# A change to a kernel

A Trainium2 kernel in raw Bass. Each change is traced through the code before it is run; then its result is given, and at the end why.

## The inputs

From the reference program:

~~~python
kernel_name = 'mk_adaln_d1_jaxref_r8_9ac680'
_drawn_inputs = setup_inputs
def setup_inputs(seed: int=0):
    np.random.seed(seed)
    _w = jnp.asarray
    def _L0_attn_setup():
        import jax, jax.numpy as jnp
        import numpy as np
        B, S, D = (1, 512, 128)
        H, W = (16, 64)
        HD = D // H
        key = jax.random.key(seed)
        k1, k2, k3 = jax.random.split(key, 3)
        x = jax.random.normal(k1, (B, S, D), dtype=jnp.float32)
        w_qkv = jax.random.normal(k2, (D, 3 * D), dtype=jnp.float32) * 0.02
        w_out = jax.random.normal(k3, (D, D), dtype=jnp.float32) * 0.02
        return {'x': x, 'w_qkv': w_qkv, 'w_out': w_out}
    _L0_attn_in = _L0_attn_setup()
    def _L0_ffn_setup():
        import jax, jax.numpy as jnp
        import numpy as np
        DIM = 128
        HID = 352
        E = 8
        TOPK = 2
        B, S = (4, 128)
        key = jax.random.key(seed)
        k_x, k_g, k1, k2, k3 = jax.random.split(key, 5)
        scale_d = 1.0 / np.sqrt(DIM)
        scale_h = 1.0 / np.sqrt(HID)
        return {'x': jax.random.normal(k_x, (B, S, DIM), dtype=jnp.float32), 'Wg': jax.random.normal(k_g, (E, DIM), dtype=jnp.float32) * scale_d, 'W1': jax.random.normal(k1, (E, HID, DIM), dtype=jnp.float32) * scale_d, 'W3': jax.random.normal(k3, (E, HID, DIM), dtype=jnp.float32) * scale_d, 'W2': jax.random.normal(k2, (E, DIM, HID), dtype=jnp.float32) * scale_h}
    _L0_ffn_in = _L0_ffn_setup()
    _L0_c = _w((lambda *s: np.random.randn(*s).astype(np.float32) * 0.05)(8, 128))
    _L0_wmod = _w((lambda *s: np.random.randn(*s).astype(np.float32) * 0.05)(128, 6 * 128) * 128 ** (-0.5))
    _d = {'L0_attn_x': _L0_attn_in['x'], 'L0_attn_w_qkv': _L0_attn_in['w_qkv'], 'L0_attn_w_out': _L0_attn_in['w_out'], 'L0_ffn_Wg': _L0_ffn_in['Wg'], 'L0_ffn_W1': _L0_ffn_in['W1'], 'L0_ffn_W3': _L0_ffn_in['W3'], 'L0_ffn_W2': _L0_ffn_in['W2'], 'L0_c': _L0_c, 'L0_wmod': _L0_wmod}
    _x0 = _d['L0_attn_x']
    _d['L0_attn_x'] = jax.random.normal(jax.random.fold_in(jax.random.key(seed), 1), (8, 256, 128), dtype=_x0.dtype)
    del _x0
    return _d
def setup_inputs(seed=0):
    import zlib
    import numpy as np
    out = dict(_drawn_inputs(seed))
    spreads = {}
    factors = {'L0_attn_w_qkv': 8.0, 'L0_attn_w_out': 8.0}
    for name, (base, spread) in spreads.items():
        noise = np.random.default_rng([zlib.crc32(name.encode()), seed]).standard_normal(out[name].shape)
        drawn = base * np.exp(spread * noise) if base else spread * noise
        out[name] = jnp.asarray(drawn.astype(out[name].dtype))
    for name, factor in factors.items():
        out[name] = (out[name] * factor).astype(out[name].dtype)
    return out
~~~

## The kernel

This version passes the check below. Parts that the changes do not touch are left out, as marked.

~~~python
from contextlib import ExitStack
import concourse.bass as bass
from concourse import mybir
F32 = mybir.dt.float32
BF16 = mybir.dt.bfloat16
I32 = mybir.dt.int32
U32 = mybir.dt.uint32
ALU = mybir.AluOpType
ACT = mybir.ActivationFunctionType
AX_X = mybir.AxisListType.X
P = 128
B, S, D = 8, 256, 128
H, W = 16, 64
HD = D // H
E, TOPK, HID = 8, 2, 352
EPS = 1e-5
NT = B * S // P
TOKENS = B * S
# ... lines 19 to 22 left out
N_EARLY = (COUNTED * TOPK * S - E * (P - 1)) // P
# ... lines 24 to 30 left out
WE = 2 * HID + KT * D
LANE = 40
WIN = W + S
# ... lines 34 to 40 stand in the diff
def _columns(table, names):
    at = 0
    for name, n in names:
        table[name] = (at, at + n)
        at += n
    return at
N_CF = _columns(CF, [("ident", P), ("headmask", H), ("iota8", E), ("base8", E), ("tokid", 2 * NT),
# ... lines 48 to 54 stand in the diff
    mod_rows = nc.dram_tensor("mod_rows", [B, 4 * D], F32, kind="Internal").ap()
    with ExitStack() as ctx:
        def sb(name, shape, dt=F32):
            return ctx.enter_context(nc.sbuf_tensor(name, shape, dt))
        def sem(name):
            return ctx.enter_context(nc.semaphore(name))
        pairs = [ctx.enter_context(nc.psum_tensor(f"pair{i}", [P, 1024], F32)) for i in range(4)]
        bank = [pairs[i // 2][:, (i % 2) * 512:(i % 2) * 512 + 512] for i in range(8)]
        X, Y, Z = pairs[0], pairs[1], pairs[2]
        Z0, Z1, M0, M1 = bank[4], bank[5], bank[6], bank[7]
        S_BANKS = (bank[0], bank[1], bank[2], bank[3])
        F_BANKS = (bank[0], bank[1], bank[4], bank[5])
        XT_BANK, H1_BANK, H3_BANK = bank[2], (bank[3], bank[0]), (bank[7], bank[1])
# ... lines 68 to 70 left out
        cb_sb = sb("cb_sb", [P, CB_USED], BF16)
        ct_sb = sb("ct_sb", [P, B])
        wqkv_sb = sb("wqkv_sb", [P, 3 * D])
# ... lines 74 to 79 stand in the diff
        idle = sb("idle", [P, 512], BF16)
        mod_t = sb("mod_t", [P, 2 * B])
        mod_s = sb("mod_s", [B, 4 * D])
        mod_a = sb("mod_a", [B, 2, D])
# ... lines 84 to 97 stand in the diff
        k_sb = [sb(f"k_sb{i}", [P, WIN]) for i in range(2)]
        v_lane = [sb(f"v_lane{i}", [P, 4 * H, LANE]) for i in range(2)]
        nd = sb("nd", [P, 4, 4, 32])
# ... lines 101 to 107 stand in the diff
        stats2 = sb("stats2", [P, 2, 6])
        mv2 = sb("mv2", [P, 2, 2])
        veps2 = sb("veps2", [P, 2])
# ... lines 111 to 159 left out
            return cr_sb[:, a:z]
        def cb_(name):
            a, z = CB[name]
# ... lines 163 to 175 stand in the diff
            return x_all[:, t, :]
        ld_c = sem("ld_c")
        ld_x0 = sem("ld_x0")
# ... lines 179 to 181 left out
        ld_b = sem("ld_b")
# ... lines 183 to 190 left out
        mod_t_ready = sem("mod_t_ready")
        mod_mm = sem("mod_mm")
        mod_done = sem("mod_done")
# ... lines 194 to 200 stand in the diff
        rest_ready = sem("rest_ready")
        nd_ready = sem("nd_ready")
        t_done = sem("t_done")
        negt_ready = sem("negt_ready")
# ... lines 205 to 214 left out
        qk_done = sem("qk_done")
# ... lines 216 to 220 left out
        kz_done = sem("kz_done")
        v_done = sem("v_done")
        v_copied = sem("v_copied")
        rt_done = sem("rt_done")
        sums_inverted = sem("sums_inverted")
# ... lines 226 to 229 left out
        y_done = sem("y_done")
        x2_ready = sem("x2_ready")
# ... lines 232 to 241 left out
        sc8_ready = sem("sc8_ready")
        top8_ready = sem("top8_ready")
        ix8_ready = sem("ix8_ready")
        hot1_ready = sem("hot1_ready")
        hot_ready = sem("hot_ready")
        hot2_ready = sem("hot2_ready")
        prefix_done = sem("prefix_done")
        junk_ready = sem("junk_ready")
# ... lines 250 to 285 left out
        def finish_part(eng, i):
            part = slice(PART * i, PART * i + PART)
            gb = mod(i, 3).unsqueeze(1).to_broadcast([P, PART, D])
# ... lines 289 to 317 left out
        def _(sp):
            xv = x.rearrange("b (a p) d -> p (b a) d", p=P)
            sp.dma_start(x_all[:, 0:4, :], xv[:, 0:4, :]).then_inc(ld_x0, 16)
            sp.dma_start(ct_sb[:, :], c_t).then_inc(ld_c, 16)
            sp.dma_start(wmod_sb[:, 0:2 * D], wmod[:, 0:2 * D]).then_inc(ld_c, 16)
            sp.dma_start(cf_sb[:, :], cf).then_inc(ld_f, 16)
# ... lines 324 to 329 stand in the diff
                sp.dma_start(wout_sb[64 * r:64 * r + 64, :], wv[r]).then_inc(ld_o, 16)
            sp.dma_start(wg_sb[:, :], wg_t).then_inc(ld_o, 16)
            sp.dma_start(cr_sb[:, :], cr).then_inc(ld_o, 16)
            sp.wait_ge(mod_done, 1)
            sp.dma_start(mod_rows, mod_s[:, :]).then_inc(mod_out, 16)
            sp.wait_ge(mod_out, 16)
            sp.dma_start(mod_bc[:, :], mod_rows.rearrange("b n -> (b n)").partition_broadcast(P)).then_inc(mod_in, 16)
            sp.dma_start(we_sb[:, :], we).then_inc(ld_e, 16)
            def load(s, r):
                if after(s, 4):
                    sp.wait_ge(xt_done, s - 3)
                    sp.wait_ge(ix_ready, s - 3)
                row = sp.value_load(table[0:1, bass.ds(s, 1)], min_val=0, max_val=N_ROWS - P)
                sp.dma_start(xt_in[r][:, :], routed[bass.ds(row, P), :]).then_inc(xt_loaded[r], 16)
            sp.wait_ge(table_ready, 1)
            for r in range(2):
                sp.wait_ge(scattered[r], 16 + 64 * ((COUNTED + 1 - r) // 2))
            for s in range(N_EARLY - 1):
                load(s, s % 4)
            sp.wait_ge(ends_ready, 1)
            sp_pads = [e for e in range(E) if e not in ACT_PADS]
            for e in sp_pads:
                pad(sp, e, padded[0])
            load(N_EARLY - 1, (N_EARLY - 1) % 4)
            sp.wait_ge(table_ready, 2)
            sp.wait_ge(padded[0], 16 * len(sp_pads))
            sp.wait_ge(padded[1], 16 * len(ACT_PADS))
            for r in scattered:
                sp.wait_ge(r, 16 + 64 * (B // 2))
            n_fours = late_fours(sp)
            with sp.Fori(N_EARLY // 4, n_fours + N_EARLY // 4) as k:
                for r in range(4):
                    load(k * 4 + r, r)
            for r in range(4):
                sp.wait_ge(y_out[r], n_fours * 16 + 4 * N_EARLY)
            rv = ranked.rearrange("(t p k) d -> p t (k d)", k=TOPK, p=P)
            for i in range(PARTS):
                part = slice(PART * i, PART * (i + 1))
                sp.dma_start(fin_y[:, part, :, :].rearrange("p t k d -> p t (k d)"),
                             rv[:, part, :]).then_inc(fin_in[i], 16)
            ov = out.rearrange("b (a p) d -> p (b a) d", p=P)
            for i in range(PARTS):
                part = slice(PART * i, PART * (i + 1))
                sp.wait_ge(part_done[i], 1)
                sp.dma_start(ov[:, part, :], fin_b[:, part, :]).then_inc(fin_out, 16)
            sp.wait_ge(fin_out, 16 * PARTS)
        @block.tensor
        def _(pe):
            mm = pe.matmul
            def warm_up(n):
                for _ in range(n):
                    mm(bank[2], idle[:, 0:P], idle[:, :], start=True, stop=True)
            def norm_t(b, m):
                pe.wait_ge(normed_ready, b + 1)
                pe.transpose(m[:, 0:P], normed[:, 0, :], ident)
# ... lines 385 to 395 stand in the diff
                b, pair = g // 2, g % 2
                par = b % 2
                if g >= 2:
# ... lines 399 to 411 stand in the diff
                elif pair == 0:
                    pe.wait_ge(k_copied, b + 1)
                    pe.wait_ge(km_pool, b)
# ... lines 415 to 421 stand in the diff
            def neg_max_t(g):
                pe.wait_ge(nd_ready, g + 1)
                for quad in range(4):
                    last = mm(M1[:, quad * P:quad * P + P], nd_high[:, quad, :, :, 1].rearrange("p j i -> p (j i)"), ident_b, start=True, stop=True)
                last.then_inc(t_done, 1)
            def scores_t(g):
                b, pair = g // 2, g % 2
                par = b % 2
                pe.wait_ge(negt_ready, g + 1)
# ... lines 431 to 442 left out
                for j in range(4):
                    mm(F_BANKS[j], group(ones_b, j), group(negt, j), start=True, stop=False, skip_group_check=True)
                for a in range(2):
                    c = 2 * pair + a
                    for j in range(4):
# ... lines 448 to 458 stand in the diff
                par = b % 2
                pe.wait_ge(exp_z, g + 1)
                pe.wait_ge(v_copied, b + 1)
                for quad in range(4):
                    for a in range(2):
                        c = 2 * pair + a
                        at = (quad // 2) * P + a * W
                        low = HD * (1 - quad % 2)
                        for j in range(4):
                            last = mm(group(Z0, j)[:, at:at + W], v_lane[par][:, c * H + 4 * j + quad, low:low + 32],
                                      pt[:, j, quad * P + a * W:quad * P + a * W + W], start=(quad == 0 and a == 0),
                                      stop=(quad % 2 == 1), skip_group_check=True)
# ... lines 471 to 483 stand in the diff
                for p in range(2):
                    last = pe.transpose(m[:, p * P:(p + 1) * P], o_n[:, p, :], ident)
                last.then_inc(ont_done, 1)
            def out_project(e, m):
                pe.wait_ge(ont_copied, e + 1)
                pe.wait_ge(woutg_ready, e + 1)
                for p in range(2):
                    last = mm(m[:, p * D:(p + 1) * D], on_t[:, p, :], wout_g[:, :], start=True, stop=True,
                              skip_group_check=True)
                last.then_inc(y_done, 1)
            def h2_transpose(e, m):
                pe.wait_ge(h2_ready, e + 1)
# ... lines 496 to 502 stand in the diff
                    at = GATE_AT + p * E
                    last = mm(m[:, at:at + E], h2_t[:, p, :], wg_sb[:, :], start=True, stop=True,
                              skip_group_check=True)
                last.then_inc(gate_done, 1)
            def prefix(e, m):
                pe.wait_ge(hot_ready, e + 1)
                for p in range(2):
                    at = m[:, PREFIX_AT + p * E:PREFIX_AT + (p + 1) * E]
                    mm(at, cb_("before"), hot_b[:, p, :], start=True, stop=False, skip_group_check=True)
                    if p:
                        mm(at, ones_b, hot_b[:, 0, :], start=False, stop=False, skip_group_check=True)
                    last = mm(at, ones_b, hot_sum[:, :], start=False, stop=True, skip_group_check=True)
                last.then_inc(prefix_done, 1)
            def count(m):
                mm(m[:, 0:E], ones_b, hot_sum[:, :], start=True, stop=True).then_inc(count_done, 1)
            def period0(b):
                if 1 <= b < B:
                    scores(2 * b + 1)
                if b >= 2:
                    pe.wait_ge(exp_z, 2 * b)
                    h2_transpose(b - 2, Z1)
                if 1 <= b < B - 1:
# ... lines 525 to 532 stand in the diff
                if b == B - 1:
                    pe.wait_ge(rows_ready, COUNTED)
                    count(M1)
                if b + 1 < B:
# ... lines 537 to 543 stand in the diff
                    if b + 1 < B:
# ... lines 545 to 550 stand in the diff
                    pe.wait_ge(max_y, 2)
                    warm_up(WARM[3])
                if b + 1 < B:
                    scores(2 * b + 2)
                if b >= 1:
# ... lines 556 to 571 stand in the diff
                    neg_max_t(2 * b + 2)
            pe.wait_ge(idle_ready, 1)
            warm_up(WARM[0])
            pe.wait_ge(ld_c, 32)
            pe.wait_ge(silu_done, 1)
            mm(Z0[:, 0:B], wmod_sb[:, D:2 * D], silu_c[:, :], start=True, stop=True)
            mm(Z0[:, B:2 * B], wmod_sb[:, 0:D], silu_c[:, :], start=True, stop=True).then_inc(mod_t_mm, 1)
            warm_up(WARM[1])
            pe.wait_ge(ld_m, 16)
            mm(Z1[0:B, :], silu_c[:, :], wmod_sb[:, 2 * D:6 * D], start=True, stop=True).then_inc(mod_mm, 1)
            pe.wait_ge(ld_f, 16)
            norm_t(0, M0)
            warm_up(WARM[2])
# ... lines 585 to 594 stand in the diff
            project_qk(1)
            scores(1)
            pe.wait_ge(v_copied, 1)
# ... lines 598 to 609 left out
            def step(s, r, stages, aside):
                if "h" in stages:
                    n = (r + 1) % 2
                    pe.wait_ge(xt_copied, s + 2)
                    mm(H1_BANK[n][:, 0:HID], x_t[n][:, :], weights((r + 1) % 4, 0, HID), start=True,
                       stop=True).then_inc(h1_done, 1)
                    mm(H3_BANK[n][:, 0:HID], x_t[n][:, :], weights((r + 1) % 4, HID, HID), start=True,
                       stop=True).then_inc(h3_done, 1)
                aside("mid")
                if "t" in stages:
                    pe.wait_ge(gated_ready, s + 1)
                    for k in range(KT):
                        last = pe.transpose(GT_BANK[r % 2][:, k * P:(k + 1) * P],
                                            gated[r % 2][:, k * P:(k + 1) * P], ident)
                    last.then_inc(gt_done, 1)
                if "x" in stages:
# ... lines 626 to 631 left out
                    pe.transpose(XT_BANK[:, 0:P], xt_in[q][:, 0:D], ident).then_inc(xt_done, 1)
                if "y" in stages:
# ... lines 634 to 637 left out
                    for k in range(KT):
                        last = mm(Y_BANK[:, 0:D], gated_t[n][:, k * P:(k + 1) * P],
                                  weights((r - 1) % 4, 2 * HID + k * D, D), start=(k == 0), stop=(k == KT - 1))
                    last.then_inc(ye_done, 1)
                aside("end")
            def aside(i, at):
# ... lines 644 to 649 stand in the diff
                        prefix(B - 1, XT_BANK)
                        pe.wait_ge(rows_ready, B - 1)
                        pe.wait_ge(hot2_ready, B)
                        count_all(XT_BANK)
                if at == "before x":
# ... lines 655 to 658 left out
                    if i == 3:
                        pe.wait_ge(x2_ready, B)
                        pe.wait_ge(junk_ready, B - 1)
                    if i == 5:
                        pe.wait_ge(sc8_ready, B)
                    if i == 6:
                        pe.wait_ge(junk_ready, B)
                        pe.wait_ge(count_read, 2)
                if at == "end":
# ... lines 668 to 671 left out
                    if i == 2:
                        prefix(B - 2, XT_BANK)
                        out_project(B - 1, XT_BANK)
                    if i == 4:
                        h2_transpose(B - 1, XT_BANK)
            def count_all(m):
                at = m[:, 0:E]
                mm(at, ones_b, hot_sum[:, :], start=True, stop=False, skip_group_check=True)
                mm(at, ones_b, hot_2[:, :], start=False, stop=True, skip_group_check=True).then_inc(count_done, 1)
            over_slots(pe, step, aside)
        @block.scalar
        def _(act):
            act.wait_ge(ld_c, 32)
            act.activation(silu_c[:, :], ct_sb[:, :], ACT.Silu).then_inc(silu_done, 1)
            act.activation(warm[:, :], ct_sb[:, 0:1], ACT.Exp)
            def modulate(b, m):
# ... lines 688 to 694 stand in the diff
                act.wait_ge(qk_done, b + 1)
                if b >= 1:
                    act.wait_ge(qm_ready, b)
                    act.wait_ge(s_done, 2 * b)
                act.activation(q_sb[:, :], M0[:, 0:S], ACT.Copy, scale=float(HD) ** -0.5).then_inc(q_copied, 1)
                act.copy(k_to[:, 0:W], M0[:, S:S + 1].to_broadcast([P, W]))
                act.copy(k_to[:, W:WIN], M0[:, S:2 * S]).then_inc(k_copied, 1)
            def copy_v(b):
# ... lines 703 to 710 stand in the diff
                act.activation(pt[:, 2 * half:2 * half + 2, :].rearrange("p j k -> p (j k)"), src[:, :],
                               ACT.Exp).then_inc(done, 1)
            def copy_neg_max(g):
                act.wait_ge(t_done, g + 1)
                act.copy(negt[:, :], M1).then_inc(negt_ready, 1)
            def copy_output(g):
# ... lines 717 to 719 left out
                act.copy(o_sb[:, g % 2, :, :].rearrange("p r q -> p (r q)"), Z0[:, 0:2 * P]).then_inc(o_copied, 1)
            def copy_on_t(e, m):
                act.wait_ge(ont_done, e + 1)
                act.copy(on_t[:, :, :].rearrange("p a d -> p (a d)"), m[:, 0:2 * P]).then_inc(ont_copied, 1)
            def copy_pay(e):
                act.wait_ge(h2_ready, e + 1)
                act.copy(pay[e % 2][:, :, 1, 0:D], pay[e % 2][:, :, 0, 0:D]).then_inc(pay_ready, 1)
            def copy_h2t(e, m):
                act.wait_ge(h2t_done, e + 1)
                act.copy(h2_t[:, :, :].rearrange("p a d -> p (a d)"), m[:, 0:2 * P]).then_inc(h2t_copied, 1)
            def period0(b):
                if b >= 2:
                    copy_h2t(b - 2, Z1)
                if b + 1 < B:
                    copy_qk(b + 1)
                if b >= 1:
                    copy_output(2 * b - 1)
                if b + 1 < B:
# ... lines 738 to 745 stand in the diff
                copy_output(2 * b)
                if b >= 2:
# ... lines 748 to 756 stand in the diff
            act.wait_ge(zeroed, 1)
            act.wait_ge(ld_f, 16)
            modulate(0, M0)
            copy_qk(0)
            copy_v(0)
            modulate(1, Z0)
# ... lines 763 to 772 left out
            def step(s, r, stages, aside):
# ... lines 774 to 776 left out
                if "x" in stages:
# ... lines 778 to 780 left out
                    act.copy(x_t[r % 2][:, :], XT_BANK[:, 0:P]).then_inc(xt_copied, 1)
                if "y" in stages:
# ... lines 783 to 786 left out
                    act.copy(y_sb[q][:, :], Y_BANK[:, 0:D]).then_inc(ye_copied, 1)
                aside("end")
            def aside(i, at):
                if at == "mid":
                    if i == 2:
                        copy_on_t(B - 1, XT_BANK)
                if at == "end":
                    if i == 0:
                        exp_to(G - 1, 1)
# ... lines 796 to 799 left out
                    if i == 4:
                        copy_h2t(B - 1, XT_BANK)
# ... lines 802 to 816 left out
        def _(dve):
            links = [0]
            def link(ins):
                links[0] += 1
# ... lines 821 to 827 stand in the diff
            last.then_inc(zeroed, 1)
            def norm_stats(t, n):
                for i in range(t, t + n):
# ... lines 831 to 846 left out
            def neg_max(g):
# ... lines 848 to 850 left out
                for half, (src, done) in enumerate(((X, max_x), (Y, max_y))):
                    dve.tensor_reduce(nd[:, :, 2 * half:2 * half + 2, 0].rearrange("p s j -> p j s"),
# ... lines 853 to 856 left out
                                  ALU.subtract).then_inc(rest_ready, 1)
                dve.wait_ge(rest_ready, g + 1)
                dve.tensor_tensor(nd[:, :, :, 2], nd[:, :, :, 1], nd_high[:, :, :, 1, 1],
# ... lines 860 to 871 stand in the diff
                x2 = x_all[:, 2 * e:2 * e + 2, :]
                dve.tensor_tensor(x2, m[:, 0:2 * D].rearrange("p (a d) -> p a d", a=2), x2, ALU.add).then_inc(x2_ready, 1)
            def stats_2(e):
# ... lines 875 to 891 left out
            def modulate_2(e):
# ... lines 893 to 898 left out
                for p in range(2):
                    last = dve.scalar_tensor_tensor(out=pay[par][:, p, 0, 0:D], in0=centred[:, p, :],
# ... lines 901 to 911 stand in the diff
                last.then_inc(top8_ready, 1)
                dve.wait_ge(top8_ready, e + 1)
                for p in range(2):
                    last = dve.max_index(ix8[:, p, :], top8[:, p, :], sc8[:, p, :])
                last.then_inc(ix8_ready, 1)
                dve.tensor_copy(top_v[:, 2 * e:2 * e + 2, :], top8[:, :, 0:TOPK])
                dve.wait_ge(ix8_ready, e + 1)
                dve.tensor_tensor(hot[:, :, :, :], ix8[:, :, 0:TOPK].unsqueeze(3).to_broadcast([P, 2, TOPK, E]),
                                  cf_("iota8").unsqueeze(1).unsqueeze(1).to_broadcast([P, 2, TOPK, E]),
                                  ALU.is_equal).then_inc(hot1_ready, 1)
                dve.wait_ge(hot1_ready, e + 1)
                dve.tensor_tensor(hot_b[:, :, :], hot[:, :, 0, :], hot[:, :, 1, :], ALU.add).then_inc(hot_ready, 1)
                dve.wait_ge(hot_ready, e + 1)
                dve.tensor_tensor(hot_2[:, :], hot_b[:, 0, :], hot_b[:, 1, :], ALU.add).then_inc(hot2_ready, 1)
            def place_rows(e, m):
                dve.wait_ge(prefix_done, e + 1)
                dve.tensor_tensor(junk[:, :, :, :], hot[:, :, :, :],
                                  m[:, PREFIX_AT:PREFIX_AT + 2 * E].rearrange("p (a e) -> p a e", a=2).unsqueeze(2)
                                  .to_broadcast([P, 2, TOPK, E]), ALU.mult).then_inc(junk_ready, 1)
            def choose_rows(e):
                dve.wait_ge(hot2_ready, e + 1)
                dve.tensor_tensor(hot_sum[:, :], hot_sum[:, :], hot_2[:, :], ALU.add)
                dve.wait_ge(junk_ready, e + 1)
                with nc.allow_low_precision(reason="one term of a sum is not zero, and whole"):
# ... lines 936 to 940 left out
            def table_tiles(early):
# ... lines 942 to 944 left out
                link(dve.tensor_tensor(cmp_e[:, :, :], n_e[:, :].unsqueeze(2).to_broadcast([1, E, NT]),
# ... lines 946 to 949 left out
            def table_sums(early):
                link(dve.tensor_tensor(cum_m[:, :, :], cr_("tri8").rearrange("p (e f) -> p e f", e=E),
                                       tiles_e[:, :].unsqueeze(1).to_broadcast([1, E, E]), ALU.mult))
                dve.tensor_tensor(jump[:, :], cr_("region") if early else hop[:, :], tiles_e[:, :], ALU.subtract)
                link(dve.tensor_reduce(cum_e[:, :], cum_m[:, :, :], AX_X, ALU.add))
            def table_passed(n):
                slots = cr_("slot").rearrange("p (s e) -> p s e", e=E)[:, 0:n, :]
                link(dve.tensor_tensor(ge[:, 0:n, :], slots, cum_e[:, :].unsqueeze(1).to_broadcast([1, n, E]), ALU.is_ge))
                dve.tensor_reduce(slot_e[:, 0:n], ge[:, 0:n, :], AX_X, ALU.add)
                link(dve.tensor_tensor(ge_t[:, 0:n, :], ge[:, 0:n, :], jump[:, :].unsqueeze(1).to_broadcast([1, n, E]),
# ... lines 960 to 980 left out
            dve.tensor_scalar(mod_t[:, 0:B], Z0[:, 0:B], 1.0, None, ALU.add)
            dve.tensor_copy(mod_t[:, B:2 * B], Z0[:, B:2 * B]).then_inc(mod_t_ready, 1)
            norm(0, 1)
            dve.wait_ge(mod_mm, 1)
            gates = Z1[0:B, :].rearrange("b (k d) -> b k d", k=4)[:, 0:4:3, :]
            mod_g = mod_s[:, :].rearrange("b (k d) -> b k d", k=4)[:, 0:4:3, :]
            dve.tensor_scalar(mod_s[:, D:2 * D], Z1[0:B, 2 * D:3 * D], 1.0, None, ALU.add)
            link(dve.tensor_scalar(mod_a[:, :, :], gates, -1.0, None, ALU.mult))
            norm(1, 1)
            dve.tensor_copy(mod_s[:, 2 * D:3 * D], Z1[0:B, D:2 * D])
            link(dve.tensor_tensor(mod_b[:, :, :], mod_a[:, :, :], gates, ALU.max))
            dve.wait_ge(quad_ready, 1)
            dve.wait_ge(kz_done, 1)
            dve.tensor_tensor(km[0][:, :, 0:W], Z0[:, 0:1].unsqueeze(1).to_broadcast([P, 4, W]),
                              quadmask[:, :].unsqueeze(2).to_broadcast([P, 4, W]), ALU.mult)
            dve.tensor_tensor(km[0][:, :, W:WIN], Z0[:, 0:S].unsqueeze(1).to_broadcast([P, 4, S]),
                              quadmask[:, :].unsqueeze(2).to_broadcast([P, 4, S]), ALU.mult).then_inc(km_dve, 1)
            dve.wait_ge(zeroed, 1)
            neg_max(0)
            link(dve.tensor_scalar(mod_b[:, :, :], mod_b[:, :, :], 0.25, None, ALU.max))
# ... lines 1001 to 1007 stand in the diff
            dve.wait_ge(ld_o, 64)
            dve.wait_ge(ld_x, 16)
            def period0(b):
                if b < B:
# ... lines 1012 to 1027 stand in the diff
                if b == 0:
                    norm_stats(8, 4)
                    dve.wait_ge(mod_in, 16)
                if b == B - 1:
                    table_tiles(True)
                    table_sums(True)
                    table_passed(N_EARLY)
                    table_rows(N_EARLY, 0)
                if b >= 1:
                    add_residual(b - 1, M0)
                if b >= 2:
                    place_rows(b - 2, M0)
                if b >= 1:
                    stats_2(b - 1)
                if b >= 2:
                    choose_rows(b - 2)
                if b >= 1:
                    aggregate_2(b - 1)
# ... lines 1046 to 1053 left out
            def rank_weights():
                dve.wait_ge(ex_ready, 2)
                link(dve.tensor_scalar(exd[:, :], ex[:, :], 1.0, None, ALU.add))
                link(dve.reciprocal(w_hi[:, :], exd[:, :]))
                dve.tensor_tensor(w_lo[:, :], ex[:, :], w_hi[:, :], ALU.mult).then_inc(w_ready, 1)
            def aside(i, at):
# ... lines 1060 to 1062 left out
                if i == 3:
                    if at == "a":
                        add_residual(B - 1, XT_BANK)
                        place_rows(B - 2, XT_BANK)
# ... lines 1067 to 1072 left out
                if i == 4:
                    if at == "a":
                        centre_2(B - 1)
# ... lines 1076 to 1082 stand in the diff
                        place_rows(B - 1, XT_BANK)
                        dve.wait_ge(count_read, 2)
                        dve.tensor_copy(table[:, 2 * N_SLOTS:2 * N_SLOTS + E], ends[:, :]).then_inc(ends_ready, 1)
# ... lines 1086 to 1136 left out
        def _(pool):
            slots = counter(pool, "slots")
            def zero_lanes(i):
                v = v_lane[i]
                pool.memset(v[:, :, :].rearrange("p h e -> p (h e)"), 0.0).then_inc(lanes_zeroed, 1)
                pool.wait_ge(lanes_zeroed, 3 * i + 1)
                pool.memset(v[:, :, 3 * HD:4 * HD], 1.0).then_inc(lanes_zeroed, 1)
                pool.wait_ge(lanes_zeroed, 3 * i + 2)
                pool.memset(v[0:W, 0:H, 3 * HD:4 * HD], 0.0).then_inc(lanes_zeroed, 1)
            def inv_std(count, t, n):
                pool.wait_ge(var_ready, count)
                pool.tensor_tensor(rstd[:, t:t + n], veps[:, t:t + n], cf_("half")[:, 0:n], ALU.pow).then_inc(rstd_ready, 1)
            def inv_std2(e):
                pool.wait_ge(var2_ready, e + 1)
                pool.tensor_tensor(rstd2[:, :], veps2[:, :], cf_("half")[:, 0:2], ALU.pow).then_inc(rstd2_ready, 1)
# ... lines 1152 to 1155 left out
            def mask_q(b):
# ... lines 1157 to 1159 left out
                pool.tensor_tensor(qm[b % 2][:, :, :], q_sb[:, :].unsqueeze(1).to_broadcast([P, 4, S]),
                                   quadmask[:, :].unsqueeze(2).to_broadcast([P, 4, S]),
                                   ALU.mult).then_inc(qm_ready, 1)
            def mask_k(b):
# ... lines 1164 to 1168 left out
                pool.tensor_tensor(km[b % 2][:, :, :], k_sb[b % 2][:, :].unsqueeze(1).to_broadcast([P, 4, WIN]),
                                   quadmask[:, :].unsqueeze(2).to_broadcast([P, 4, WIN]),
# ... lines 1171 to 1175 left out
                for k in range(TOPK):
                    at = bass.IndirectOffsetOnAxis(ap=row_u[e % 2][:, 2 * p + k:2 * p + k + 1], axis=0)
                    pool.indirect_dma_start(routed[:, :], at, pay[e % 2][:, p, k, :], None).then_inc(scattered[e % 2], 16)
# ... lines 1179 to 1188 stand in the diff
            mask_q(0)
            pool.wait_ge(ld_o, 64)
            for p in range(2):
                pool.dma_start(routed[E * REGION + p * W:E * REGION + (p + 1) * W, :],
                               cf_("padrow", W)).then_inc(scattered[p], 16)
# ... lines 1194 to 1242 left out
def constants():
# ... lines 1244 to 1247 left out
    put("ident", np.eye(P))
    put("headmask", row // HD == np.arange(H))
# ... lines 1250 to 1253 left out
    put("half", -0.5)
# ... lines 1255 to 1262 left out
    put = lambda name, a: g.__setitem__((slice(None), slice(*CB[name])), np.reshape(a, (P, -1)))
    put("ident", np.eye(P))
# ... lines 1265 to 1267 left out
    late = np.where(np.arange(W) > row % W, MASKED, 0.0)
    put("late", np.repeat(late[:, None], 4, 1))
    put("none", np.full((P, 4 * W), MASKED))
    return f, v, g.astype(mybir.dt.np(BF16))
def kernel(L0_attn_x, L0_attn_w_qkv, L0_attn_w_out, L0_ffn_Wg, L0_ffn_W1, L0_ffn_W3, L0_ffn_W2, L0_c, L0_wmod):
# ... lines 1273 to 1282 left out
    arrays = {
        "x": a(L0_attn_x), "c_t": a(np.asarray(L0_c).T), "wqkv": a(L0_attn_w_qkv), "wout": a(L0_attn_w_out),
        "wmod": a(L0_wmod), "wg_t": a(np.asarray(L0_ffn_Wg).T), "we": a(we), "cf": f, "cr": v, "cb": g,
# ... lines 1286 to 1289 left out
    out = nc.dram_tensor("out", [B, S, D], F32, kind="ExternalOutput").ap()
# ... lines 1291 to 1293 left out
~~~

## The check

Each version is built for the chip and then run in the instruction-level simulator with its race detector on. The run must end, and the outputs must be finite and agree with the reference within bounds. A version can fail by a data race, a semaphore race, a deadlock, NaN or inf, wrong values, a read of memory that it has not written, or a refusal by the build. The simulator fills memory that was never written with NaN and refuses most reads of bytes that still belong to an earlier tile.

## Change 1, to the kernel above

~~~diff
--- before.py
+++ after.py
@@ -34,7 +34,6 @@
 OUT_OF_RANGE = 1.0e6
 MASKED = -1.0e30
 G = 2 * B
-RCOLS = 72
 CF = {}
 CR = {}
 CB = {}
@@ -48,7 +47,7 @@
                      ("padrow", PAY), ("half", NT)])
 N_CR = _columns(CR, [("steps", E * NT), ("tri8", E * E), ("slot", N_LATE * E), ("region", E), ("fours", N_LATE // 4)])
 N_CB = _columns(CB, [("ident", P), ("before", P), ("ones", P), ("region", E), ("late", 4 * W), ("none", 4 * W)])
-CB_USED = CB["late"][0] + W
+CB_USED = CB["late"][0]
 def build(nc, x, c_t, wqkv, wout, wmod, wg_t, we, cf, cr, cb, out):
     routed = nc.dram_tensor("routed", [N_ROWS, PAY], F32, kind="Internal").ap()
     ranked = nc.dram_tensor("ranked", [TOPK * TOKENS, D], F32, kind="Internal").ap()
@@ -74,6 +73,7 @@
         wout_sb = sb("wout_sb", [P, D])
         wmod_sb = sb("wmod_sb", [P, 6 * D])
         wg_sb = sb("wg_sb", [P, E])
+        late32 = sb("late32", [P, W + 32], BF16)
         we_sb = sb("we_sb", [P, E * WE])
         silu_c = sb("silu_c", [P, B])
         warm = sb("warm", [P, 1])
@@ -84,14 +84,13 @@
         mod_b = sb("mod_b", [B, 2, D])
         mod_bc = sb("mod_bc", [P, B * 4 * D])
         quadmask = sb("quadmask", [P, 4])
-        perm_o = sb("perm_o", [P, RCOLS])
         x_all = sb("x_all", [P, NT, D])
         stats = sb("stats", [P, NT, 6])
         mv = sb("mv", [P, NT * 2])
         veps = sb("veps", [P, NT])
         rstd = sb("rstd", [P, NT])
         normed = sb("normed", [P, 2, D])
-        h_t = sb("h_t", [P, WIN])
+        h_t = sb("h_t", [P, S])
         q_sb = sb("q_sb", [P, S])
         qm = [sb(f"qm{i}", [P, 4, S]) for i in range(2)]
         km = [sb(f"km{i}", [P, 4, WIN]) for i in range(2)]
@@ -101,7 +100,7 @@
         negt = sb("negt", [P, 512], BF16)
         pt = sb("pt", [P, 4, 512])
         o_sb = sb("o_sb", [P, 2, 2, P])
-        rden = sb("rden", [P, 4, 8])
+        rden = sb("rden", [P, 16, 2])
         o_n = sb("o_n", [P, 2, P])
         on_t = sb("on_t", [P, 2, P])
         wout_g = sb("wout_g", [P, D])
@@ -163,13 +162,10 @@
             return cb_sb[:, a:z]
         ident, ident_b, headmask = cf_("ident"), cb_("ident"), cf_("headmask")
         ones_b = cb_("ones")
-        late = cb_sb[:, CB["late"][0]:CB["late"][0] + W]
         nd_high = nd[:, :, :, :].rearrange("p s j i -> p (s j i)").bitcast(BF16).rearrange(
             "p (s j i h) -> p s j i h", s=4, j=4, h=2)
         def group(t, j):
             return t[32 * j:32 * j + 32]
-        def half(t, i):
-            return t[64 * i:64 * i + 64]
         def mod(b, which):
             return mod_bc[:, (b * 4 + which) * D:(b * 4 + which + 1) * D]
         def x_tile(t):
@@ -194,7 +190,6 @@
         zeroed = sem("zeroed")
         lanes_zeroed = sem("lanes_zeroed")
         quad_ready = sem("quad_ready")
-        perm_ready = sem("perm_ready")
         s_done = sem("s_done")
         max_x = sem("max_x")
         max_y = sem("max_y")
@@ -324,6 +319,10 @@
             sp.dma_start(wmod_sb[:, 2 * D:6 * D], wmod[:, 2 * D:6 * D]).then_inc(ld_m, 16)
             sp.dma_start(wqkv_sb[:, :], wqkv).then_inc(ld_w, 16)
             sp.dma_start(cb_sb[:, :], cb[:, 0:CB_USED]).then_inc(ld_b, 16)
+            la = CB["late"][0]
+            for j in range(4):
+                sp.dma_start(late32[32 * j:32 * j + 32, 0:W], cb[0:32, la:la + W]).then_inc(ld_b, 16)
+                sp.dma_start(late32[32 * j:32 * j + 32, W:W + 32], cb[32:64, la + 32:la + W]).then_inc(ld_b, 16)
             sp.dma_start(x_all[:, 4:NT, :], xv[:, 4:NT, :]).then_inc(ld_x, 16)
             wv = wout.rearrange("(j r e) n -> r j e n", j=4, r=2)
             for r in range(2):
@@ -385,11 +384,11 @@
                 pe.transpose(m[:, P:2 * P], normed[:, 1, :], ident).then_inc(nt_done, 1)
             def project_qk(b):
                 pe.wait_ge(ht_ready, b + 1)
-                mm(M0[:, 0:S], wqkv_sb[:, 0:D], h_t[:, W:WIN], start=True, stop=True)
-                mm(M0[:, S:2 * S], wqkv_sb[:, D:2 * D], h_t[:, W:WIN], start=True, stop=True).then_inc(qk_done, 1)
+                mm(M0[:, 0:S], wqkv_sb[:, 0:D], h_t[:, :], start=True, stop=True)
+                mm(M0[:, S:2 * S], wqkv_sb[:, D:2 * D], h_t[:, :], start=True, stop=True).then_inc(qk_done, 1)
             def project_v():
-                for c in range(4):
-                    last = mm(M1[:, c * P:(c + 1) * P], h_t[:, c * W:c * W + 2 * W], wqkv_sb[:, 2 * D:3 * D],
+                for t in range(2):
+                    last = mm(M1[:, t * P:(t + 1) * P], h_t[:, t * P:(t + 1) * P], wqkv_sb[:, 2 * D:3 * D],
                               start=True, stop=True)
                 last.then_inc(v_done, 1)
             def scores(g):
@@ -399,13 +398,16 @@
                     pe.wait_ge(exp_x, g - 1)
                 if g >= 1:
                     pe.wait_ge(max_y, g)
-                for n in range(2):
-                    for a in range(2):
-                        for i in range(2):
-                            sv = S_BANKS[2 * i + n].rearrange("p (s k) -> p s k", s=4)
-                            mm(half(sv, a)[:, :, W:2 * W], half(ident_b, i)[:, 64 * i:64 * i + 64],
-                               half(late, i).unsqueeze(1).to_broadcast([W, 4, W]), start=True, stop=False,
-                               skip_group_check=True)
+                late = late32[:, 0:W].unsqueeze(1).to_broadcast([P, 4, W])
+                later = late32[:, W:W + 32].unsqueeze(1).to_broadcast([P, 4, 32])
+                for a in range(2):
+                    for j in range(4):
+                        sv = S_BANKS[j].rearrange("p (s k) -> p s k", s=4)
+                        one = group(ident_b, j)[:, 32 * j:32 * j + 32]
+                        mm(sv[64 * a:64 * a + 32, :, W:2 * W], one, group(late, j), start=True, stop=False,
+                           skip_group_check=True)
+                        mm(sv[64 * a + 32:64 * a + 64, :, W + 32:2 * W], one, group(later, j), start=True, stop=False,
+                           skip_group_check=True)
                 if g == 0:
                     pe.wait_ge(q_copied, 1)
                     pe.wait_ge(km_dve, 1)
@@ -415,7 +417,7 @@
                 for a in range(2):
                     c = 2 * pair + a
                     for j in range(4):
-                        last = mm(half(S_BANKS[j], a), group(q_sb, j)[:, c * W:c * W + W],
+                        last = mm(S_BANKS[j][64 * a:64 * a + 64, :], group(q_sb, j)[:, c * W:c * W + W],
                                   group(km[par], j)[:, :, c * W:c * W + 2 * W], start=False, stop=True,
                                   skip_group_check=True)
                 last.then_inc(s_done, 1)
@@ -448,11 +450,16 @@
                         fv = F_BANKS[j].rearrange("p (s q) -> p s q", s=4)
                         mm(fv[:, :, a * W:(a + 1) * W], group(k_sb[par], j)[:, c * W:c * W + 2 * W],
                            group(qm[par], j)[:, :, c * W:(c + 1) * W], start=False, stop=False, skip_group_check=True)
-                for n in range(2):
-                    for i in range(2):
-                        fv = F_BANKS[2 * i + n].rearrange("p (s q) -> p s q", s=8)
-                        one = half(ident_b, i)[:, 64 * i:64 * i + 64].unsqueeze(1).to_broadcast([W, 8, W])
-                        last = mm(half(fv, 1), half(late, i), one, start=False, stop=True, skip_group_check=True)
+                for j in range(4):
+                    one = group(ident_b, j)[:, 32 * j:32 * j + 32].unsqueeze(1).to_broadcast([32, 8, 32])
+                    fv = F_BANKS[j].rearrange("p (s q) -> p s q", s=8)
+                    mm(fv[64:128, :, 0:32], group(late32, j)[:, 0:W], one, start=False, stop=False,
+                       skip_group_check=True)
+                for j in range(4):
+                    one = group(ident_b, j)[:, 32 * j:32 * j + 32].unsqueeze(1).to_broadcast([32, 8, 32])
+                    fv = F_BANKS[j].rearrange("p (s q) -> p s q", s=8)
+                    last = mm(fv[96:128, :, 32:64], group(late32, j)[:, W:W + 32], one, start=False, stop=True,
+                              skip_group_check=True)
                 last.then_inc(f_done, 1)
             def pv(g):
                 b, pair = g // 2, g % 2
@@ -471,13 +478,10 @@
                 last.then_inc(pv_done, 1)
             def output_t(e):
                 pe.wait_ge(o_copied, 2 * e + 2)
-                if e == 0:
-                    pe.wait_ge(perm_ready, 1)
                 for p in range(2):
                     for r in range(2):
-                        at = (2 * p + r) * RCOLS
-                        last = mm(M0[:, at:at + RCOLS], o_sb[:, p, r, :], perm_o[:, :], start=True, stop=True,
-                                  skip_group_check=True)
+                        at = (2 * p + r) * P
+                        last = pe.transpose(M0[:, at:at + P], o_sb[:, p, r, :], ident)
                 last.then_inc(rt_done, 1)
             def on_transpose(e, m):
                 pe.wait_ge(on_ready, e + 1)
@@ -496,7 +500,7 @@
                 for p in range(2):
                     last = pe.transpose(m[:, p * P:(p + 1) * P], pay[e % 2][:, p, 0, 0:D], ident)
                 last.then_inc(h2t_done, 1)
-            GATE_AT, PREFIX_AT = 4 * RCOLS, 2 * P
+            GATE_AT, PREFIX_AT = 2 * P + 2 * E, 2 * P
             def gate(e, m):
                 pe.wait_ge(h2t_copied, e + 1)
                 for p in range(2):
@@ -525,8 +529,11 @@
                     project_qk(b + 1)
                 if b >= 1:
                     pv(2 * b - 1)
+                if b < B:
+                    pe.wait_ge(negt_ready, 2 * b + 1)
+                if b >= 2:
+                    gate(b - 2, M1 if b < B else Z1)
                 if b + 1 < B:
-                    pe.wait_ge(negt_ready, 2 * b + 1)
                     project_v()
                 if b < B:
                     scores_t(2 * b)
@@ -537,7 +544,6 @@
                     pe.wait_ge(k_copied, b + 2)
                 if b >= 2:
                     pe.wait_ge(x2_ready, b - 1)
-                    gate(b - 2, M0)
                 if b >= 1:
                     output_t(b - 1)
                 if b < B:
@@ -545,6 +551,8 @@
                         pe.wait_ge(v_copied, b + 2)
                     else:
                         pe.wait_ge(count_read, 1)
+                    if b >= 2:
+                        pe.wait_ge(sc8_ready, b - 1)
                     neg_max_t(2 * b + 1)
             def period1(b):
                 if b == 0:
@@ -556,16 +564,13 @@
                     pe.wait_ge(exp_z, 2 * b + 1)
                     on_transpose(b - 1, Z1)
                 pv(2 * b)
-                if b >= 2:
-                    pe.wait_ge(sc8_ready, b - 1)
-                    prefix(b - 2, M0)
                 if b >= 1:
                     out_project(b - 1, M0)
                 scores_t(2 * b + 1)
+                if b >= 2:
+                    prefix(b - 2, M0)
                 if b >= 1:
                     pe.wait_ge(x2_ready, b)
-                if b >= 2:
-                    pe.wait_ge(junk_ready, b - 1)
                 if b + 2 < B:
                     norm_t(b + 2, M0)
                 if b + 1 < B:
@@ -585,10 +590,10 @@
             pe.wait_ge(ld_w, 16)
             pe.wait_ge(ht_ready, 1)
             pe.wait_ge(mod_t_ready, 1)
-            mm(Z0[:, 0:S], wqkv_sb[:, D:2 * D], h_t[:, W:WIN], start=True, stop=True).then_inc(kz_done, 1)
+            mm(Z0[:, 0:S], wqkv_sb[:, D:2 * D], h_t[:, :], start=True, stop=True).then_inc(kz_done, 1)
             project_qk(0)
             project_v()
-            pe.wait_ge(ld_b, 16)
+            pe.wait_ge(ld_b, 16 * 9)
             scores(0)
             norm_t(1, Z0)
             pe.wait_ge(k_copied, 1)
@@ -644,6 +649,7 @@
                 if at == "mid":
                     if i == 2:
                         on_transpose(B - 1, XT_BANK)
+                        pe.wait_ge(sc8_ready, B - 1)
                     if i == 5:
                         gate(B - 1, XT_BANK)
                     if i == 6:
@@ -688,7 +694,7 @@
                 act.wait_ge(nt_done, b + 1)
                 if b >= 1:
                     act.wait_ge(v_done, b)
-                act.activation(h_t[:, W:WIN], m[:, 0:S], ACT.Identity, bias=mod_t[:, B + b:B + b + 1],
+                act.activation(h_t[:, :], m[:, 0:S], ACT.Identity, bias=mod_t[:, B + b:B + b + 1],
                                scale=mod_t[:, b:b + 1]).then_inc(ht_ready, 1)
             def copy_qk(b):
                 k_to = k_sb[b % 2]
@@ -703,8 +709,11 @@
                 act.wait_ge(v_done, b + 1)
                 if b < 2:
                     act.wait_ge(lanes_zeroed, 3 * b + 3)
-                act.copy(v_lane[b % 2][:, :, HD:2 * HD],
-                         M1.rearrange("p (h e) -> p h e", e=HD)).then_inc(v_copied, 1)
+                to = v_lane[b % 2][:, :, HD:2 * HD].rearrange("p (t n h) e -> p t n h e", t=2, n=2)
+                v = M1[:, 0:2 * P].rearrange("p (t h e) -> p t h e", t=2, e=HD)
+                act.copy(to[:, :, 1, :, :], v)
+                act.copy(to[W:2 * W, :, 0, :, :], v[0:W])
+                act.copy(to[0:W, 1, 0, :, :], v[W:2 * W, 0, :, :]).then_inc(v_copied, 1)
             def exp_to(g, half):
                 src, done = (X, exp_x) if half == 0 else (Z, exp_z)
                 act.wait_ge(f_done, g + 1)
@@ -738,8 +747,8 @@
                     copy_v(b + 1)
                 if b < B:
                     exp_to(2 * b, 0)
+                    exp_to(2 * b, 1)
                     copy_neg_max(2 * b + 1)
-                    exp_to(2 * b, 1)
             def period1(b):
                 if b >= 1:
                     copy_on_t(b - 1, Z1)
@@ -748,9 +757,8 @@
                     copy_pay(b - 2)
                 exp_to(2 * b + 1, 0)
                 if b + 1 < B:
+                    exp_to(2 * b + 1, 1)
                     copy_neg_max(2 * b + 2)
-                if b + 1 < B:
-                    exp_to(2 * b + 1, 1)
                 if b + 2 < B:
                     modulate(b + 2, M0)
             act.wait_ge(mod_t_ready, 1)
@@ -821,7 +829,6 @@
                 ins.then_inc(dve_link, 1)
                 dve.wait_ge(dve_link, links[0])
             dve.memset(idle[:, :], 0.0).then_inc(idle_ready, 1)
-            dve.memset(h_t[:, 0:W], 0.0)
             dve.memset(nd[:, :, :, :].rearrange("p s j i -> p (s j i)"), 0.0)
             for i in range(2):
                 last = dve.memset(gated[i][:, HID:HIDP], 0.0)
@@ -860,12 +867,11 @@
                                   ALU.subtract).then_inc(nd_ready, 1)
             def divide_output(e):
                 dve.wait_ge(rt_done, e + 1)
-                rv = M0[:, 0:4 * RCOLS].rearrange("p (x c) -> p x c", c=RCOLS)
-                dve.reciprocal(rden[:, :, :], rv[:, :, 64:RCOLS]).then_inc(sums_inverted, 1)
+                rv = M0.rearrange("p (x k d) -> p x k d", k=4, d=HD)
+                dve.reciprocal(rden[:, :, :], rv[:, :, 2:4, 0]).then_inc(sums_inverted, 1)
                 dve.wait_ge(sums_inverted, e + 1)
-                dve.tensor_tensor(o_n[:, :, :].rearrange("p a (r g d) -> p (a r) g d", r=2, g=8),
-                                  rv[:, :, 0:64].rearrange("p x (g d) -> p x g d", g=8),
-                                  rden[:, :, :].unsqueeze(3).to_broadcast([P, 4, 8, HD]),
+                dve.tensor_tensor(o_n[:, :, :].rearrange("p a (x k d) -> p (a x) k d", k=2, d=HD), rv[:, :, 0:2, :],
+                                  rden[:, :, :].unsqueeze(3).to_broadcast([P, 16, 2, HD]),
                                   ALU.mult).then_inc(on_ready, 1)
             def add_residual(e, m):
                 dve.wait_ge(y_done, e + 1)
@@ -901,11 +907,18 @@
                                                     scalar=rstd2[:, p:p + 1], in1=mod(e, 2), op0=ALU.mult,
                                                     op1=ALU.add)
                 last.then_inc(h2_ready, 1)
-            GATE_AT, PREFIX_AT = 4 * RCOLS, 2 * P
-            def choose_experts(e, m):
+            GATE_AT, PREFIX_AT = 2 * P + 2 * E, 2 * P
+            def read_gate(e, m):
                 dve.wait_ge(gate_done, e + 1)
+                if e + 4 <= B:
+                    dve.wait_ge(v_copied, e + 4)
+                if e >= 1:
+                    dve.wait_ge(hot1_ready, e)
                 dve.tensor_copy(sc8[:, :, :].rearrange("p a e -> p (a e)"),
                                 m[:, GATE_AT:GATE_AT + 2 * E]).then_inc(sc8_ready, 1)
+            def choose_experts(e):
+                if e >= 1:
+                    dve.wait_ge(junk_ready, e)
                 dve.wait_ge(sc8_ready, e + 1)
                 for p in range(2):
                     last = dve.max(top8[:, p, :], sc8[:, p, :])
@@ -1001,7 +1014,7 @@
             link(dve.tensor_scalar(mod_a[:, :, :], gates, 0.0, 2.0, ALU.is_ge, ALU.mult))
             dve.scalar_tensor_tensor(out=mod_g, in0=mod_a[:, :, :], scalar=-1.0, in1=mod_b[:, :, :], op0=ALU.add,
                                      op1=ALU.mult).then_inc(mod_done, 1)
-            dve.wait_ge(ld_b, 16)
+            dve.wait_ge(ld_b, 16 * 9)
             dve.tensor_copy(hot_sum[:, :], cb_("region"))
             dve.memset(taken[:, 0:1], 0.0)
             dve.memset(used[:, :], 0.0)
@@ -1012,16 +1025,19 @@
                     neg_max(2 * b + 1)
                 if b == B - 1:
                     read_counts(M1, 1)
-                if b >= 1:
-                    divide_output(b - 1)
-                if b >= 2:
-                    choose_experts(b - 2, M0)
                 if b == 0:
                     norm_stats(4, 4)
                 if b == 1:
                     norm_stats(12, 4)
                 if b + 2 < B:
                     norm(b + 2, 2 if b < 2 else 3 if b < 4 else 4)
+                if b == B:
+                    divide_output(b - 1)
+                if b >= 2:
+                    read_gate(b - 2, M1 if b < B else Z1)
+                    choose_experts(b - 2)
+                if 1 <= b < B:
+                    divide_output(b - 1)
             def period1(b):
                 if b + 1 < B:
                     neg_max(2 * b + 2)
@@ -1076,7 +1092,8 @@
                     if at == "b":
                         modulate_2(B - 1)
                 if i == 5 and at == "b":
-                    choose_experts(B - 1, XT_BANK)
+                    read_gate(B - 1, XT_BANK)
+                    choose_experts(B - 1)
                 if i == 6:
                     if at == "b":
                         read_counts(XT_BANK, 2)
@@ -1179,10 +1196,6 @@
             zero_lanes(0)
             pool.wait_ge(ld_f, 16)
             inv_std(1, 0, 4)
-            block4 = ident.rearrange("p (j k d) -> p j k d", j=4, k=4)
-            pool.tensor_copy(perm_o[:, 0:64].rearrange("p (j k d) -> p j k d", j=4, k=2), block4[:, :, 0:2, :])
-            pool.tensor_copy(perm_o[:, 64:RCOLS].rearrange("p (j k) -> p j k", j=4),
-                             block4[:, :, 2:4, 0]).then_inc(perm_ready, 1)
             pool.wait_ge(quad_ready, 1)
             pool.wait_ge(normed_ready, 2)
             zero_lanes(1)
~~~

### Trace

1. The diff in order:
- `RCOLS` is removed. `CB_USED` now stops before "late", and `late32` [P, 96] BF16 is added.
- `perm_o` and `perm_ready` are removed. `h_t` shrinks to [P, S] and `rden` becomes [P,16,2].
- SP issues eight small DMAs into `late32` on `ld_b`; the waits become 144.
- `project_qk` and `project_v` read `h_t` unpadded, and V is two matmuls into M1 0:256.
- The `scores` and `scores_t` masks use 32-row tiles.
- `output_t` is four transposes filling M0.
- `gate` moves from M0 to M1 (Z1 at b = B), columns 272:288, before `project_v`. `neg_max_t` gains a `sc8_ready` wait.
- PE period1: `prefix(b-2, M0)` moves from before `out_project` to after `scores_t`. The waits on `sc8_ready` and `junk_ready` go.
- The aside at i == 2 gains a `sc8_ready` wait.
- ACT: `modulate` writes all of `h_t`, `copy_v` becomes three copies, and `exp_to` and `copy_neg_max` swap.
- DVE: the `h_t` memset goes, `divide_output` is re-indexed, `choose_experts` splits off `read_gate`, and period0 is reordered.
- Pool: the `perm_o` copies go.

2. Masks. Row i of "late" is MASKED where column > i % 64. `late32[32j+i, 0:64]` holds row i, and `late32[32j+i, 64:96]` holds row 32+i, columns 32..63, which is masked where c' > i. In `scores`, rows 0..31 of each half get the full 64 columns and rows 32..63 get columns 32..63. The omitted block (row ≥ 32, column < 32) is never masked. For one bank the four quadrants each get one `start=True`: 0 and 32 at a=0, 64 and 96 at a=1. The Trainium skill (PSUM page) says this clears bits per bank and quadrant, so the later `start=False` product adds on the mask and overwrites elsewhere. Row group j alone touches `S_BANKS[j]`, so row tiles do not collide. In `scores_t`, out[k, q] = late[q, k] for q < 32 over 64 keys, then keys and queries 32..63. This is correct.

3. `ld_b`: 1 + 4·2 = 9 DMAs of 16 give 144. PE and DVE both wait `16 * 9`, so every byte of `late32` has landed before `scores(0)`. Any further `ld_b` wait would be in left-out lines.

4. V. Chunk c needs token block c-1 in partitions 0..63 and block c in 64..127. With t = c // 2, odd chunks are the direct copy. Even chunks take `v[0:W]` into the upper half. Chunk 2 takes `v[W:2*W, 0]` into the lower half. The lower half of chunk 0 keeps `zero_lanes`' zeros, which nothing overwrites. All three copies run on ScalarE's strict FIFO, with the increment on the third. The shapes [P,2,16,8], [64,2,16,8] and [64,16,8] agree.

5. Output. M0 columns are (p r)(j k d) with j=4, k=4, d=8. `rv` is [P,16,4,8], sums sit at k = 2..3, d = 0, and `rden` [P,16,2] fits. `o_n` split as (a x) k d has x = r·4 + j, the same order as before. All 512 columns are written by four transposes. Values are unchanged.

6. Gate in M1. Does DVE's read meet a PE write there? Take b = 2, e = 0. PE waits `negt_ready` 5, so ACT has finished with M1. It then runs the gate and `project_v` for batch 3. DVE waits `v_copied, e + 4` = 4, which is that V, so PE and ACT are both done with M1. `neg_max_t(5)` then waits `sc8_ready` 1. At b = 7 there is no `project_v`, and DVE runs `read_counts(M1, 1)` before `read_gate`, so `count(M1)` lies behind it. It writes columns 0:8 only and its start clears bits, not data. This closes.

7. Deadlock in period0? `read_gate(b-2)` needs V of b+1. ACT gets there after `copy_h2t`, `copy_qk` and `copy_output`, none of which needs the current `read_gate`. `choose_experts(e)` waits `junk_ready` e, which is `place_rows(e-1)` in the previous period1. In the tail, PE waits `sc8_ready` B-1 right after needing `on_ready` B. DVE runs `read_gate(B-2)` directly after `divide_output(B-1)`. No cycle shows. The banks behind `GT_BANK` and `Y_BANK` are left out.

8. `prefix` in M0. Before, PE issued `prefix(b-2, M0)` and then `out_project(b-1, M0)`, whose `y_done` released DVE only after both writes. Now the order is `out_project(b-1, M0)` with `last.then_inc(y_done, 1)`, then `scores_t(2 * b + 1)`, then `prefix(b - 2, M0)`. DVE's `add_residual` starts at `dve.wait_ge(y_done, e + 1)` and reads `m[:, 0:2 * D]` of M0. Does anything hold `prefix` until that read is over? Its wait is `hot_ready` e+1. With b = 2 that is `hot_ready` 1, raised by `choose_experts(0)` in DVE period0(2), before `add_residual(1)`. `scores_t(5)` waits `negt_ready` 6, whose chain is `nd_ready` 6 from period0(2), also earlier. Its lines 431 to 442 are left out. The `x2_ready` wait follows `prefix` in the printed code. So a PE write of columns 256:272 and a DVE read of columns 0:256 of bank 6, partitions 0..127, have no printed order.

9. The other side of the same move. PE waits `x2_ready` b, raised by `add_residual`, and then `norm_t(b + 2, M0)` writes M0 0:256. DVE's next M0 access is `place_rows(b - 2, M0)`, which reads 256:272. The removed `pe.wait_ge(junk_ready, b - 1)` was what held `norm_t` back. Could `norm_t`'s own `normed_ready` b+3 do it? At b = 2 that is `normed_ready` 5, from `norm(4, ...)` in DVE period0(2), before period1. It does not. `prefix_done` orders only `prefix` before the read. For b = 2..5, PE's transpose and DVE's `tensor_tensor` can therefore be on bank 6 together. These steps leave no hidden callee on the PE side, since `norm_t` and the end of period1 are printed.

10. Are the bytes also exposed? `project_qk(b+2)` overwrites 256:512 in the next period0. `h2_transpose(b-1)` first waits `h2_ready` b. The call of `modulate_2(b-1)` is in a left-out line, probably after `place_rows` in period1. The byte overlap is probably ordered; the bank overlap of step 9 comes earlier and is not. The Trainium skill (PSUM page) says different engines on one bank and quadrant collide even at disjoint columns, with no arbitration, and that PSUM must be guarded by bank and quadrant. The columns being different does not close this.

11. Weighing. Masks, V layout, output layout, the M1 gate and the semaphore counts hold. The fault is in M0 during period1 from b = 2. `prefix` against `add_residual` is met first, then `norm_t` against `place_rows`, where the guarding `junk_ready` wait was dropped. The second is unordered on printed lines alone. It depends on overlap being judged by order rather than by one lucky timing. The forecast is a PSUM bank conflict reported as a data race.

Verdict before the run: it fails with a data race (chance of passing: 24 in 100).

### Result

The version failed with a data race.

~~~text
PsumBankConflict: PSUM bank conflict (core 0): DVE READ(pair3) and the earlier PE WRITE(pair3) both use PSUM bank 6, partitions 0-31, and nothing orders them: the earlier instruction is PE instruction #539 and engine DVE is only synchronized with PE instructions through #514.
Prior Instruction I-1142 :  PE Matmult out=[dt.float32@pair3_set+264:[[1024, 128], [1, 8]]] in=[dt.bfloat16@hot_sum_set:[[8, 128], [1, 8]], dt.bfloat16@cb_sb_set+256:[[392, 128], [1, 128]]] start_tensor_calc=False stop_tensor_calc=True tile_size=(128, 128) tile_position=(0, 0)  update:S[prefix_done]++1
Current Instruction I-4259 : DVE TensorTensor wait:S[y_done]>=2 out=[dt.float32@x_all_set+256:[[2048, 128], [1, 256]]] in=[dt.float32@pair3_set:[[1024, 128], [1, 256]], dt.float32@x_all_set+256:[[2048, 128], [1, 256]]] op=AluOpType.add  update:S[x2_ready]++1
~~~

## Trying a fix

Step 8 found it: `pair3_set+264` is `prefix(0, M0)` at b = 2, PE #539, while `y_done` >= 2 covers PE only through #514. `prefix` must follow `x2_ready`. Step 9's unguarded `norm_t` needs `junk_ready` again. This keeps `prefix` after `scores_t`.

~~~diff
--- before.py
+++ after.py
@@ -568,8 +568,9 @@
                     out_project(b - 1, M0)
                 scores_t(2 * b + 1)
+                if b >= 1:
+                    pe.wait_ge(x2_ready, b)
                 if b >= 2:
                     prefix(b - 2, M0)
-                if b >= 1:
-                    pe.wait_ge(x2_ready, b)
+                    pe.wait_ge(junk_ready, b - 1)
                 if b + 2 < B:
                     norm_t(b + 2, M0)
~~~

`x2_ready` b ends the residual read before `prefix` writes bank 6; `prefix_done` then releases `place_rows(b - 2, M0)`, and `junk_ready` b-1 ends that read before `norm_t`. No cycle arises: `add_residual` needs only `y_done`, raised earlier, and precedes `place_rows` on DVE. No space or count changes. The remaining risk is a second fault in the tail, where the banks behind `GT_BANK` and `Y_BANK` are not printed. Chance of passing: 77 in 100.

The patched version passed the check.

The pass bears out that `prefix` now writes after the residual read in the simulator; the patched version was not run on a chip. The patch orders both pairs, though the `junk_ready` line was not tested alone. "`prefix` must follow `x2_ready`" is too strong: issuing it ahead of `out_project`, as before the change, would also order the pair.

## Why change 1 failed

The deciding rule is in the Trainium skill's PSUM page: two engines on one bank and quadrant must be ordered, even at disjoint columns. Before the change `prefix` was issued ahead of `out_project`, so `y_done` covered both writes, and the `junk_ready` wait held `norm_t`. The page reports such collisions as errors that mostly give the reader wrong data, so a chip is exposed whenever the two overlap in time (not run).

The trace in hindsight. Step 8 decided it: it names the reported pair and the missing order. Step 9's second fault, `norm_t(b + 2, M0)` against `place_rows` for b = 2 to 5, follows from the printed calls, but no run reported it; the patched version closes it with the restored `junk_ready` wait. The body of `norm`, which is taken to raise `normed_ready`, is left out, so "on printed lines alone" in step 11 says too much. Step 7 left the tail banks open, and step 10 guessed the place of the `modulate_2` call; the failure rests on neither. Step 8 left the hidden lines of `scores_t` open, and the message settles that they give no order. The pass supports the readings of masks, V and output in steps 2, 4 and 5 in the simulator, as those lines stay.

To carry over. When a matmul moves behind the one whose semaphore releases another engine's access, check whether it writes the PSUM bank of that access in a quadrant that they share, whatever the columns, and which wait still orders it.
